# A change to a kernel

A Trainium2 kernel in raw Bass. Each change is traced through the code before it is run; then its result is given, and at the end why.

## The inputs

The reference program's inputs, by name, type and shape:

~~~text
x: float32 [8, 128, 256]
ctx_2048: float32 [8, 128, 256]
mask_BxS2_bk0: bool [8, 128]
L0_attn_W_attn: float32 [256, 768]
L0_attn_W_proj: float32 [256, 256]
L0_attn_lambda_q1: float32 [256]
L0_attn_lambda_k1: float32 [256]
L0_attn_lambda_q2: float32 [256]
L0_attn_lambda_k2: float32 [256]
L0_xattn_W_fc: float32 [256, 256]
L0_xattn_b_fc: float32 [256]
L0_xattn_W_q: float32 [256, 256]
L0_xattn_b_q: float32 [256]
L0_xattn_W_k: float32 [256, 256]
L0_xattn_b_k: float32 [256]
L0_xattn_W_v: float32 [256, 256, 1, 1]
L0_xattn_b_v: float32 [256]
L0_ffn_ln1_w: float32 [256]
L0_ffn_ln2_w: float32 [256]
L0_ffn_kv_d_w: float32 [256, 64]
L0_ffn_q_d_w: float32 [256, 64]
L0_ffn_k_u_w: float32 [64, 128]
L0_ffn_v_u_w: float32 [64, 256]
L0_ffn_q_u_w: float32 [64, 128]
L0_ffn_rope_k_w: float32 [256, 128]
L0_ffn_rope_q_w: float32 [64, 128]
L0_ffn_o_w: float32 [256, 256]
L0_ffn_sh_gate: float32 [256, 128]
L0_ffn_sh_up: float32 [256, 128]
L0_ffn_sh_down: float32 [128, 256]
L0_ffn_r_gate: float32 [7, 256, 128]
L0_ffn_r_up: float32 [7, 256, 128]
L0_ffn_r_down: float32 [7, 128, 256]
L0_ffn_router_w: float32 [256, 7]
L0_ffn_router_b: float32 [7]
L1_attn_Wq: float32 [256, 256]
L1_attn_Wk: float32 [256, 256]
L1_attn_Wv: float32 [256, 256]
L1_attn_Wo: float32 [256, 256]
L1_attn_gamma: float32 [16]
L1_attn_beta: float32 [16]
L1_ffn_router_w: float32 [64, 256]
L1_ffn_gate_up_proj: float32 [64, 128, 256]
L1_ffn_down_proj: float32 [64, 256, 64]
L1_ffn_shared_gate_w: float32 [64, 256]
L1_ffn_shared_up_w: float32 [64, 256]
L1_ffn_shared_down_w: float32 [256, 64]
L1_ffn_shared_expert_gate_w: float32 [1, 256]
~~~

## The kernel

This version passes the check below. Parts that the changes do not touch are left out, as marked.

~~~python
from contextlib import ExitStack
import numpy as np
import concourse.bass as bass
from concourse import mybir
F32 = mybir.dt.float32
BF16 = mybir.dt.bfloat16
F32R = mybir.dt.float32r
I32 = mybir.dt.int32
U8 = mybir.dt.uint8
ALU = mybir.AluOpType
ACT = mybir.ActivationFunctionType
AX_X = mybir.AxisListType.X
P = 128
NB = 8
D = 256
KC = D // P
NH = 16
# ... lines 18 to 22 left out
E0, E1 = 8, 65
# ... lines 24 to 26 left out
C_ID, C_TRI, C_NEG, C_COS, C_SIN, C_MASK, C_SEL, C_R = 0, 128, 256, 384, 512, 640, 644, 646
C_END = 646 + 16
WEIGHTS = {
# ... lines 30 to 33 left out
    "w1_qk": KC * 512, "w1_v": KC * D, "w1_o": KC * D, "w_rt1": KC * E1,
# ... lines 35 to 44 left out
def build(nc, t_in, out):
# ... lines 46 to 50 left out
    soft = dict(attn, mx=2, sub=2, exp=2, pt_ps=4, pt_a=3, pt_d=1)
# ... lines 52 to 56 left out
    ROUTE0 = Phase("route0", dict(rc=1, rt_ps=1, rt_sb=1, ht_m=1, ht_h=1, ht=1, lg_ps=1, lg_sb=1))
    RULE0 = Phase("rule0", dict(lg_e=1, r1=1, r2=1, r3=8, r4=1, r5=1, r6=1, cb=1, cbt_ps=2, cbt_sb=2), turns=1)
    MOE0 = Phase("moe0", dict(bst=8, bag=8, bve=2, bpw=2, x_out=8), turns=1)
    ATTN1 = Phase("attn1", dict(attn, **norm, fm_g=1, fm_b=1, fm_s=1, fm_c=1, fm_q=1, fm_v=1, fm_e=1, fm_p=1, fm_r=1, fm_y=1, yt_ps=1,
                                k_a=1, qk_a=1, sub=2, exp=2, ze=1, **proj))
    XATTN1 = Phase("xattn1", dict(common, s_ps=1, mxr=1, mx=1, exp=1, pt_ps=1, pt_a=1, pr_ps=1, rec=1, rv=1,
                                  z_sb=1, bst=1, bag=1, bve=1, bpw=1, x_out=1))
    ROUTE1 = Phase("route1", dict(rc=1, rt_ps=1, rt_sb=1, ht_m=1, ht_h=1, ht=1, lg_ps=1, lg_sb=1))
# ... lines 65 to 67 left out
    with ctx:
        def sb(name, shape, dt=F32):
            return ctx.enter_context(nc.sbuf_tensor(name, shape, dt))
        def sem(name):
            return ctx.enter_context(nc.semaphore(name))
# ... lines 73 to 81 left out
        CONST = sb("CONST", [P, C_END])
# ... lines 83 to 95 left out
        rcur, rtT = sb("rcur", [P, D]), sb("rtT", [P, KC, P])
# ... lines 97 to 104 left out
        PR = sb("PR", [P, NH, P])
# ... lines 106 to 126 left out
        lg0, lg1 = sb("lg0", [P, NB, E0]), sb("lg1", [P, NB, E1])
# ... lines 128 to 132 left out
        ex = sb("ex", [P, NB, E1])
        es = sb("es", [P, NB, 64])
        rsm = sb("rsm", [P, 4, NB])
        cbs0, cbs1 = sb("cbs0", [P, NB, E0]), sb("cbs1", [P, NB, E1])
        cbT = sb("cbT", [E1, NB, P])
# ... lines 138 to 140 left out
        wb = [lent(PR, k, NB * P) for k in range(2)]
# ... lines 142 to 149 left out
        T = [ctx.enter_context(nc.psum_tensor(f"T{k}", [P, 512], F32)) for k in range(2)]
        M = ctx.enter_context(nc.psum_tensor("M", [P, 512], F32))
# ... lines 152 to 154 left out
        ident = CONST[:, C_ID:C_ID + P]
        tri = CONST[:, C_TRI:C_TRI + P]
        names = sorted(Phase.total)
        sems = {n: sem("s_" + n) for n in names}
# ... lines 159 to 172 left out
        def wait(eng, ph, s, i, k=0, past=False):
            per = ph.fires.get(s, 0)
            if per == 0 and (k or not (isinstance(i, int) or past)):
                return
            if per == 0:
                i = 0
            v = ph.base.get(s, 0) + per * i + k
            if isinstance(v, int) and v <= 0:
                return
            eng.wait_ge(sems[s], v)
        s_apart = {"dve": sem("s_apart_dve"), "pool": sem("s_apart_pool"), "act": sem("s_apart_act")}
        def apart(eng, who):
            eng.sem_inc(s_apart[who], 1)
        def at(buf, i):
            return buf[:, i, :] if isinstance(i, int) else buf[:, bass.ds(i, 1), :]
# ... lines 188 to 193 stand in the diff
            return W["cols"][:, c:c + 1]
        XT_SCALE = {"mla0": 0, "route0": 2}
        QB, KB, FB = 4, 6, 8
        D0 = nc.dram_tensor("route0_w", (E0, NB * P), F32, kind="Internal").ap()
        D1 = nc.dram_tensor("route1_w", (E1, NB * P), F32, kind="Internal").ap()
        block = ctx.enter_context(nc.Block())
        MOES = {
            "moe0": dict(ph=MOE0, prev=ROUTE0, rule=RULE0, w=t_in["blocks0"], dram=D0, cols=E0, n=8, scale=0.125, u0=0, dmas=1),
            "moe1": dict(ph=MOE1, prev=ROUTE1, rule=RULE1, w=t_in["blocks1"], dram=D1, cols=E1, n=33, scale=1.0, u0=16, dmas=2),
        }
        BEFORE = {"moe0": 0, "moe1": MOES["moe0"]["n"] // 2 * MOES["moe0"]["dmas"]}
        def spread_in(name, k, slot):
            m = MOES[name]
            before = 16 * (BEFORE[name] - (slot == 0))
            return before + 16 * m["dmas"] * k if isinstance(k, int) else k * (16 * m["dmas"]) + before
# ... lines 209 to 212 left out
        def _(sp):
# ... lines 214 to 231 left out
            def moe(name, which):
# ... lines 233 to 237 left out
                def load_b(n, slot):
# ... lines 239 to 244 left out
                    else:
                        spread(E1 - 1 if first else n * 2 - 2, 0, 64)
                        spread(E1 - 1 if first else n * 2 - 1, 64, 64)
# ... lines 248 to 292 left out
        def walk(turn, eng, start=None, rule=None, experts=None, last=None):
            for name, chain in (("moe0", [ATTN0, XATTN0, MLA0]), ("moe1", [ATTN1, XATTN1])):
# ... lines 295 to 317 left out
        def _(pool):
# ... lines 319 to 331 left out
            def a0(ph, i):
                if "rms_p" in ph.fires:
                    power(ph, i, "rms_e", "rms_p", rms[:, 2:3], rms[:, 1:2])
            def low(ph, i):
                wait(pool, ph, "ht_m", i, 1)
                dst = HTl[:, :, i, :] if isinstance(i, int) else HTl[:, :, bass.ds(i, 1), :]
                apart(pool, "pool")
                pool.tensor_tensor(dst, rtT[:, :, :], xm[:, :, :], ALU.subtract).then_inc(sems["ht"], 1)
            def a1(ph, i, old):
                if ph in (ATTN1, XATTN1):
                    return
                wait(pool, ph, "k_sb" if ph is MLA0 else "k_a", i, 1)
                masked(ph, i, 0)
                if old and ph in (ATTN0, XATTN0):
                    d2(*old)
                masked(ph, i, 1)
            def e(ph, i):
                if ph is XATTN0:
# ... lines 350 to 354 left out
                    pool.tensor_tensor(at(X, i), at(X, i), R["bv"][:, :], ALU.add).then_inc(sems["xbv"], 1)
            def d2(ph, i):
                if "bve" in ph.fires:
                    power(ph, i, "bve", "bpw", rstd[:, :], bve[:, :])
                if ph is MLA0:
                    power(ph, i, "hms", "hpw", hrm[:, 2:3], hrm[:, 1:2])
                    wait(pool, ph, "hpw", i, 1)
                    apart(pool, "pool")
                    pool.tensor_tensor(at(H, i), z[:, :], hrm[:, 2:3].to_broadcast([P, D]), ALU.mult).then_inc(sems["hn"], 1)
# ... lines 364 to 370 left out
            def y(ph, i):
                if ph is ATTN1:
# ... lines 373 to 380 left out
                        pool.wait_ge(s_dn, n * 2 + (2 * b0 - 2))
                    pool.tensor_tensor(blkl[slot][:, :], blk[slot][:, :], blkm[:, :], ALU.subtract).then_inc(s_bl, 1)
                return split
            def start(m):
                splitter(m)(0, 0, 1)
            def experts(m, name):
                blocks(pool, m, splitter(m), lambda *a: None)
            def last(ph):
                for h in range(2):
                    wait(pool, ph, "bve", 0, h + 1)
# ... lines 391 to 396 stand in the diff
                    a1(*now, old)
                    y(*now)
                if after:
                    a0(*after)
                    e(*after)
                if router(old):
                    low(*router(old))
            walk(turn, pool, start, experts=experts, last=last)
        @block.scalar
        def _(act):
            act.wait_ge(s_cst, 16)
            def wait_src(ph, i):
                before = {"xattn0": ATTN0, "mla0": XATTN0, "attn1": MOE0, "xattn1": ATTN1}
# ... lines 410 to 413 left out
                if ph.name in before:
                    if ph is ATTN1:
                        act.wait_ge(sems["x_out"], MOE0.base["x_out"] + 1 + i)
                    else:
                        wait(act, before[ph.name], "x_out", i, 1)
            def router_tokens(ph, i):
                wait(act, MLA0, "hn", i, 1) if ph is ROUTE0 else wait(act, XATTN1, "x_out", i, 1)
                wait(act, ph, "rt_ps", i)
                apart(act, "act")
                act.activation(rcur[:, :], at(H if ph is ROUTE0 else X, i), ACT.Copy).then_inc(sems["rc"], 1)
            def router_xt(ph, i):
                wait(act, ph, "rt_ps", i, 1)
                wait(act, ph, "lg_ps", i)
# ... lines 427 to 433 stand in the diff
                wait(act, ph, "ht_m", i, 1)
                dst = HTh[:, :, i, :] if isinstance(i, int) else HTh[:, :, bass.ds(i, 1), :]
                apart(act, "act")
                act.activation(dst, xm[:, :, :], ACT.Copy).then_inc(sems["ht_h"], 1)
            def tokens(ph, i):
                wait_src(ph, i)
                wait(act, ph, "xt_ps", i)
                if "rms_e" in ph.fires:
                    wait(act, ph, "rms_e", i)
                    apart(act, "act")
                    act.activation(junk_a[:, :], at(X, i), ACT.Square,
                                   accum_out=rms[:, 0:1]).then_inc(sems["xc0"], 1)
                else:
                    apart(act, "act")
                    act.activation(xcur[:, :], at(X, i), ACT.Copy).then_inc(sems["xcur"], 1)
            def scaled(ph, i):
                if "rms_e" in ph.fires:
                    wait(act, ph, "rms_p", i, 1)
                    apart(act, "act")
                    act.activation(xcur[:, :], at(X, i), ACT.Copy,
                                   scale=rms[:, 2:3]).then_inc(sems["xcur"], 1)
            def a0(ph, i):
                if isinstance(i, int) and ph is XATTN0:
                    act.wait_ge(s_w["b"], NW["b"])
                wait(act, ph, "xt_ps", i, 1)
                src = M[:, 0:D].rearrange("p (k t) -> p k t", k=KC)
                if ph.name in XT_SCALE:
                    for k in range(KC):
                        ins = act.activation(xT[:, k, :], src[:, k, :], ACT.Copy, scale=col(XT_SCALE[ph.name] + k))
                    ins.then_inc(sems["xt_sb"], 1)
                else:
                    act.activation(xT[:, :, :], src, ACT.Copy).then_inc(sems["xt_sb"], 1)
            def a1(ph, i):
# ... lines 467 to 472 left out
                t0 = T[0][:, :].rearrange("p (k t) -> p k t", t=P)
                t1 = T[1][:, :].rearrange("p (k t) -> p k t", t=P)
                if ph is XATTN1:
                    return
                if ph is ATTN1:
                    return
                if ph in (ATTN0, XATTN0):
# ... lines 480 to 482 left out
                    if ph is ATTN0:
                        if first:
                            act.wait_ge(s_lam, 4)
                        act.activation(raw[:, :, :], t0[:, KC:2 * KC, :], ACT.Copy).then_inc(sems["k_a"], 1)
                        for r_, rows in enumerate(HALVES):
                            ins = act.activation(stat[rows, :, r_, :], t0[rows, 0:KC, :], ACT.Copy, scale=qscale[rows, 0:1])
# ... lines 489 to 498 left out
            def e(ph, i):
                if ph is XATTN0:
                    wait(act, ph, "rf_ps", i, 1)
                    t1 = T[1][:, :].rearrange("p (k t) -> p k t", t=P)
# ... lines 503 to 505 left out
                if ph is MLA0:
                    wait(act, ph, "lat_ps", i, 1)
                    wait(act, ph, "v_ps", i)
                    act.activation(latT[:, :], M[:, 256:256 + P], ACT.Copy).then_inc(sems["lat_sb"], 1)
                if ph is ATTN1:
# ... lines 511 to 513 left out
            def values(ph, i):
# ... lines 515 to 518 left out
                act.activation(dst, M[:, 256:512].rearrange("p (h d) -> p h d", h=NH), ACT.Copy).then_inc(sems["va_sb"], 1)
            def y(ph, i):
                if ph is ATTN1:
                    t1 = T[1][:, :].rearrange("p (k t) -> p k t", t=P)
# ... lines 523 to 525 left out
                    act.activation(raw[:, :, :], t1[:, 0:KC, :], ACT.Copy).then_inc(sems["k_a"], 1)
                    for r_, rows in enumerate(HALVES):
                        ins = act.activation(stat[rows, :, r_, :], t1[rows, KC:2 * KC, :], ACT.Copy)
                    ins.then_inc(sems["qk_a"], 1)
            def b(ph, i, h):
                if ph is XATTN1 and h:
                    return
                if ph is XATTN1:
                    wait(act, ph, "mx", i, 1)
                    wait(act, ph, "pt_ps", i)
                    act.activation(PR[:, 0, :], S[:, 0:P], ACT.Exp, scale=1.0 / 16, bias=mxm[:, 1:2], accum_out=recm[:, 0:1]).then_inc(sems["exp"], 1)
                    return
                wait(act, ph, "sub", i, h + 1)
                hs = slice(8 * h, 8 * h + 8)
                if ph is ATTN1:
                    wait(act, ph, "o_ps", i)
                    act.activation(PT[:, hs, :], SM[:, hs, :], ACT.Square, scale=0.25).then_inc(sems["exp"], 1)
                else:
                    wait(act, ph, "pt_ps", i)
                    act.activation(PR[:, hs, :], SM[:, hs, :], ACT.Exp,
                                   scale=1.0 if ph is ATTN0 else 0.25).then_inc(sems["exp"], 1)
            def root(ph, i):
                if ph is ATTN1:
                    wait(act, ph, "fm_e", i, 1)
                    act.activation(fms[:, 3, :], fms[:, 2, :], ACT.Sqrt).then_inc(sems["fm_p"], 1)
            def c(ph, i, part):
                if ph is XATTN1:
                    if part:
                        return
                    wait(act, ph, "pt_ps", i, 1)
                    act.activation(PT[:, 0, :], T[0][:, 0:P], ACT.Copy).then_inc(sems["pt_a"], 1)
                    return
                if ph is ATTN1:
                    return
                q = (0, 2, 3)[part]
                wait(act, ph, "pt_ps", i, q + 1)
                act.activation(PT[:, 4 * q:4 * q + 4, :], T[1 - q % 2][:, :], ACT.Copy).then_inc(sems["pt_a"], 1)
            def d1(ph, i):
                if "ot_ps" in ph.fires:
                    wait(act, ph, "ot_ps", i, 1)
                    act.activation(OT[:, :, :], M[:, 0:D], ACT.Copy).then_inc(sems["ot_sb"], 1)
            def rule(ph):
                if ph is RULE0:
                    n = E0
                    wait(act, ROUTE0, "lg_sb", NB)
                    act.activation(ex[:, :, 0:E0], lg0[:, :, :], ACT.Exp, scale=-1.0).then_inc(sems["lg_e"], 1)
                else:
                    n = E1
                    wait(act, ph, "r3", 0, 1)
                    act.activation(ex[:, :, 0:64], sel[:, :, :], ACT.Exp)
                    act.activation(ex[:, :, 64:65], lg1[:, :, 64:65], ACT.Exp, scale=-1.0).then_inc(sems["lg_e"], 1)
                for h, bank in enumerate((OB, T[1])):
                    wait(act, ph, "cbt_ps", 0, h + 1)
                    act.activation(cbT[0:n, 4 * h:4 * h + 4, :], bank[0:n, :].rearrange("e (b t) -> e b t", b=4),
                                   ACT.Copy).then_inc(sems["cbt_sb"], 1)
            def splitter(m):
                b0 = m["u0"] // 2
                def split(n, slot, k):
# ... lines 584 to 586 left out
                    act.activation(blkh[slot][:, :], blkm[:, :], ACT.Copy).then_inc(s_bh, 1)
# ... lines 588 to 590 left out
            def experts(m, name):
                def hidden_high(half, u):
                    act.wait_ge(s_hm, u + 1)
                    if not isinstance(u, int) or u >= 2:
                        act.wait_ge(s_dn, u - 1)
                    act.activation(hidh[half][:, :], hidm[half][:, :], ACT.Copy).then_inc(s_hh, 1)
                def unit(half, u, slot, k):
                    act.wait_ge(s_gu, u + 1)
                    if not isinstance(u, int) or u >= 2:
                        act.wait_ge(s_hid, u - 1)
                    act.activation(sil[half][:, :], T[half][:, :], ACT.Silu).then_inc(s_sil, 1)
# ... lines 602 to 607 stand in the diff
                    a1(*now)
                    y(*now)
                if before:
                    c(*before, 0)
                    b(*before, 1)
                if after and after[0] is not ATTN1:
                    tokens(*after)
                if router(old):
                    router_tokens(*router(old))
                if now and now[0] is not ATTN1:
                    values(*now)
                if before:
                    c(*before, 1)
                if router(old):
                    router_xt(*router(old))
                if before:
                    c(*before, 2)
                if after:
                    scaled(*after)
                    a0(*after)
                if now and now[0] is not ATTN1:
# ... lines 629 to 631 left out
                if now and now[0] is ATTN1:
# ... lines 633 to 635 left out
                if before:
                    d1(*before)
                if router(old):
                    high(*router(old))
            walk(turn, act, start, rule, experts)
        @block.vector
        def _(dve):
            dve.wait_ge(s_cst, 16)
            dve.tensor_copy(identb[:, :], ident).then_inc(s_init, 1)
# ... lines 645 to 661 left out
            def a0(ph, i):
                if "rms_e" in ph.fires:
                    wait(dve, ph, "xc0", i, 1)
                    wait(dve, ph, "rms_p", i)
                    dve.tensor_scalar(rms[:, 1:2], rms[:, 0:1], 1.0 / D, EPS, ALU.mult, ALU.add).then_inc(sems["rms_e"], 1)
            def reference_features(ph, i):
                if ph is XATTN0:
                    wait(dve, ph, "rn_ps", i, 1)
                    wait(dve, ph, "xbv", i, 1)
                    dve.tensor_tensor(at(X, i), M[:, 0:D], at(X, i), ALU.add).then_inc(sems["x_ref"], 1)
            def a1(ph, i):
                if ph is MLA0:
                    for s, tb, cc, dst in ((1, T[1], C_SIN, rope2), (0, T[0], C_COS, rope1)):
                        wait(dve, ph, "qk_ps" if s == 0 else "rot_ps", i, 1)
                        dve.tensor_tensor(dst[:, :, :], tb[:, :].rearrange("p (k t) -> p k t", t=P),
                                          CONST[:, cc:cc + P].unsqueeze(1).to_broadcast([P, 2 * KC, P]),
                                          ALU.mult).then_inc(sems["rope_a" if s == 0 else "rope_b"], 1)
                    wait(dve, ph, "rope_a", i, 1)
                    wait(dve, ph, "rope_b", i, 1)
                    wait(dve, ph, "mv_sb", i)
                    wait(dve, ph, "s_ps", i)
                    dve.tensor_tensor(raw[:, :, :], rope1[:, KC:2 * KC, :], rope2[:, KC:2 * KC, :],
                                      ALU.add).then_inc(sems["k_sb"], 1)
                    for r_, rows in enumerate(HALVES):
                        ins = dve.tensor_tensor(stat[rows, :, r_, :], rope1[rows, 0:KC, :], rope2[rows, 0:KC, :], ALU.add)
                    ins.then_inc(sems["q_sb"], 1)
            def bits(ph, i):
                wait(dve, ph, "rt_sb", i, 1)
                wait(dve, ph, "ht_h", i)
                wait(dve, ph, "ht", i)
                dve.tensor_scalar(xm[:, :, :].bitcast(I32), rtT[:, :, :].bitcast(I32), HIGH, None,
                                  ALU.bitwise_and).then_inc(sems["ht_m"], 1)
            def logits(ph, i):
                wait(dve, ph, "lg_ps", i, 1)
# ... lines 696 to 702 stand in the diff
                src = T[0][:, :].rearrange("p (h d) -> p h d", d=HD)
                def g(c_):
                    return R["gb"][:, c_ * HD:c_ * HD + HD].unsqueeze(1).to_broadcast([P, 2 * NH, HD])
                def per_head(k):
                    return fms[:, k, :].unsqueeze(2).to_broadcast([P, 2 * NH, HD])
                if part == 0:
                    wait(dve, ph, "qk_ps", i, 1)
                    wait(dve, ph, "fm_q", i)
                    wait(dve, ph, "yt_ps", i)
# ... lines 712 to 719 left out
                if part == 1:
# ... lines 721 to 724 left out
                if part == 2:
# ... lines 726 to 755 left out
            def rule1(ph):
                wait(dve, ROUTE1, "lg_sb", NB)
                for i in range(NB):
                    dve.max(m8[:, i, :], lg1[:, i, 0:64]).then_inc(sems["r1"], 1)
                wait(dve, ph, "r1", 0, NB)
                for i in range(NB):
                    ins = dve.match_replace(rep1[:, i, :], m8[:, i, :], lg1[:, i, 0:64], -3e38)
                ins.then_inc(sems["r2"], 1)
                dve.tensor_tensor(sel[:, :, :], lg1[:, :, 0:64], m8[:, :, 0:1].to_broadcast([P, NB, 64]),
# ... lines 765 to 767 left out
                dve.tensor_tensor(sel[:, :, :], lg1[:, :, 0:64], rep1[:, :, :], ALU.not_equal).then_inc(sems["r4"], 1)
# ... lines 769 to 779 left out
            def b(ph, i, h, after):
                if ph is XATTN1:
                    if h:
                        return
                    if isinstance(i, int) and i == 0:
                        wait(dve, ph, "sub", i)
                    wait(dve, ph, "s_ps", i, 1)
                    wait(dve, ph, "exp", i)
                    dve.tensor_reduce(mxm[:, 0:1], S[:, 0:P], AX_X, ALU.max).then_inc(sems["mxr"], 1)
                    wait(dve, ph, "mxr", i, 1)
                    dve.tensor_scalar(mxm[:, 1:2], mxm[:, 0:1], -1.0 / 16, None, ALU.mult).then_inc(sems["mx"], 1)
                    return
                hs = slice(8 * h, 8 * h + 8)
                s_in = S[:, 1024 * h:1024 * h + 1024].rearrange("p (h t) -> p h t", h=8)
                wait(dve, ph, "s_ps", i, h + 1)
                if ph is ATTN1:
                    wait(dve, ph, "exp", i)
                    dve.tensor_tensor(SM[:, hs, :], s_in, tri.unsqueeze(1).to_broadcast([P, 8, P]),
                                      ALU.mult).then_inc(sems["sub"], 1)
                    return
                dve.tensor_reduce(mx[:, hs], s_in, AX_X, ALU.max).then_inc(sems["mx"], 1)
                if h and after:
                    reference_features(*after)
                wait(dve, ph, "mx", i, h + 1)
                wait(dve, ph, "exp", i)
                dve.tensor_tensor(SM[:, hs, :], s_in, mx[:, hs].unsqueeze(2).to_broadcast([P, 8, P]),
                                  ALU.subtract).then_inc(sems["sub"], 1)
            def c(ph, i, part):
                if ph is XATTN1:
                    if part:
                        return
                    wait(dve, ph, "exp", i, 1)
                    wait(dve, ph, "z_sb", i)
                    dve.reciprocal(recm[:, 1:2], recm[:, 0:1]).then_inc(sems["rec"], 1)
                    wait(dve, ph, "rec", i, 1)
                    v = VALID[:, i:i + 1] if isinstance(i, int) else VALID[:, bass.ds(i, 1)]
                    dve.tensor_tensor(recm[:, 2:3], recm[:, 1:2], v, ALU.mult).then_inc(sems["rv"], 1)
                    return
                if part == 0:
                    if ph is not ATTN1:
                        wait(dve, ph, "pt_ps", i, 2)
                        dve.tensor_copy(PT[:, 4:8, :], T[0][:, :]).then_inc(sems["pt_d"], 1)
                    return
                ob = OB[:, 0:NH * (HD + 1)].rearrange("p (h d) -> p h d", h=NH)
                wait(dve, ph, "o_ps", i, 1)
                den = ob[:, :, HD:HD + 1]
                if ph is ATTN1:
                    dve.tensor_scalar(mx[:, :], den, EPS, None, ALU.add).then_inc(sems["ze"], 1)
                    wait(dve, ph, "ze", i, 1)
                    den = mx[:, :]
                dve.reciprocal(rec[:, :], den).then_inc(sems["rec"], 1)
                wait(dve, ph, "rec", i, 1)
                wait(dve, ph, "z_sb", i)
                dve.tensor_tensor(O[:, :].rearrange("p (h d) -> p h d", h=NH), ob[:, :, 0:HD],
                                  rec[:, :].unsqueeze(2).to_broadcast([P, NH, HD]), ALU.mult).then_inc(sems["o_sb"], 1)
            def layernorm(ph, i):
# ... lines 836 to 843 left out
                dve.tensor_scalar(at(X, i), z[:, :], bag[:, 0:1], rstd[:, 0:1], ALU.subtract, ALU.mult).then_inc(sems["x_out"], 1)
            def d2(ph, i):
                wait(dve, ph, "x_out", i)
                if ph is XATTN0:
                    wait(dve, ph, "o_sb", i, 1)
                    dve.tensor_tensor(z[:, :], O[:, :], at(X, i), ALU.add).then_inc(sems["z_sb"], 1)
                elif ph is XATTN1:
                    wait(dve, ph, "pr_ps", i, 1)
                    wait(dve, ph, "rv", i, 1)
                    dve.scalar_tensor_tensor(z[:, :], in0=OB[:, 0:D], scalar=recm[:, 2:3], in1=at(X, i),
                                             op0=ALU.mult, op1=ALU.add).then_inc(sems["z_sb"], 1)
                elif ph is ATTN0:
                    wait(dve, ph, "pr_ps", i, 1)
                    dve.scalar_tensor_tensor(z[:, :], in0=OB[:, 0:D], scalar=OUT0, in1=at(X, i),
                                             op0=ALU.mult, op1=ALU.add).then_inc(sems["z_sb"], 1)
                elif ph is MLA0:
                    wait(dve, ph, "pr_ps", i, 1)
                    wait(dve, ph, "hn", i)
                    dve.tensor_tensor(z[:, :], OB[:, 0:D], at(X, i), ALU.add).then_inc(sems["z_sb"], 1)
                    wait(dve, ph, "z_sb", i, 1)
                    dve.tensor_tensor(at(X, i), z[:, :], at(X, i), ALU.add).then_inc(sems["xh"], 1)
# ... lines 865 to 869 left out
                else:
                    wait(dve, ph, "pr_ps", i, 1)
                    dve.tensor_tensor(z[:, :], OB[:, 0:D], at(X, i), ALU.add).then_inc(sems["z_sb"], 1)
# ... lines 873 to 885 left out
            def experts(m, name):
                ub = [M, OB]
# ... lines 888 to 934 left out
                        dve.tensor_scalar(X[:, i, :], S[:, i * D:i * D + D], bag8[:, i, 0:1], rstd8[:, i:i + 1],
                                          ALU.subtract, ALU.mult).then_inc(sems["x_out"], 1)
            def turn(now, before, after, old):
                if now:
                    a1(*now)
                if before:
                    c(*before, 0)
                if after:
                    a0(*after)
                if after:
# ... lines 945 to 956 stand in the diff
                if before and before[0] is not ATTN1:
                    c(*before, 1)
                if after:
                    feature_map(*after, 2)
                if now:
                    b(*now, 1, after)
                if before:
                    d2(*before)
            walk(turn, dve, start, rule, experts, last)
        @block.tensor
        def _(pe):
# ... lines 968 to 970 left out
            def over_k(out_, lhsT, rhs):
                for k in range(KC):
                    ins = mm(out_, lhsT(k), rhs(k), start=(k == 0), stop=(k == KC - 1))
                return ins
            def a0(ph, i):
                wait(pe, ph, "xcur", i, 1)
                wait(pe, ph, "va_sb", i)
                wait(pe, ph, "xt_sb", i)
                for k in range(KC):
                    ins = pe.transpose(M[:, k * P:k * P + P], xcur[:, k * P:k * P + P], ident)
                ins.then_inc(sems["xt_ps"], 1)
            def a1(ph, i):
                first = isinstance(i, int) and i == 0
                t0 = T[0][:, :].rearrange("p (k t) -> p k t", t=P)
                t1 = T[1][:, :].rearrange("p (k t) -> p k t", t=P)
                if ph is ATTN1:
                    return
                wait(pe, ph, "xt_sb", i, 1)
                if ph is XATTN1:
                    cx = CTXT[:, :, i, :] if isinstance(i, int) else CTXT[:, :, bass.ds(i, 1), :]
                    wait(pe, ph, "exp", i)
# ... lines 992 to 1000 left out
                if ph is ATTN0:
# ... lines 1002 to 1004 left out
                    for c in range(4):
                        ins = over_k(t0[:, c, :], lambda k: w[:, k, c * P:c * P + P], lambda k: xT[:, k, :])
                    ins.then_inc(sems["qk_ps"], 1)
                if ph is XATTN0:
                    wait(pe, ph, "rf_sb", i, 1)
                    for k in range(KC):
                        ins = pe.transpose(M[:, k * P:k * P + P], rT[:, k, :], ident)
                    ins.then_inc(sems["rn_ps"], 1)
                    for n, wn in enumerate(("wx_q", "wx_k")):
                        w = wv(wn)
                        for c in range(KC):
                            ins = over_k(t0[:, KC * n + c, :], lambda k: w[:, k, c * P:c * P + P], lambda k: rT[:, KC * n + k, :])
# ... lines 1017 to 1019 left out
                if ph is MLA0:
                    kx, kr, up = wv("wm_kx"), wv("wm_kr"), wv("wm_up", 3)
                    for c in range(KC):
                        over_k(t1[:, KC + c, :], lambda k: kr[:, k, c * P:c * P + P], lambda k: xT[:, k, :])
# ... lines 1024 to 1034 left out
                    mm(M[:, 256:512], latT[:, :], up[:, 2, :]).then_inc(sems["v_ps"], 1)
                    return
                src = rT[:, KC:2 * KC, :] if ph is XATTN0 else xT[:, :, :]
                over_k(M[:, 256:512], lambda k: src[:, k, :], lambda k: v[:, k, :]).then_inc(sems["v_ps"], 1)
            def e(ph, i):
                first = isinstance(i, int) and i == 0
                if ph is XATTN0:
# ... lines 1042 to 1044 left out
                    w, t1 = wv("wx_fc"), T[1][:, :].rearrange("p (k t) -> p k t", t=P)
                    cx = CTXT[:, :, i, :] if isinstance(i, int) else CTXT[:, :, bass.ds(i, 1), :]
                    for c in range(KC):
                        over_k(t1[:, KC + c, :], lambda k: w[:, k, c * P:c * P + P], lambda k: cx[:, k])
                    wait(pe, ph, "xt_sb", i, 1)
                    for c in range(KC):
                        ins = over_k(t1[:, c, :], lambda k: w[:, k, c * P:c * P + P], lambda k: xT[:, k, :])
                    ins.then_inc(sems["rf_ps"], 1)
                if ph is MLA0:
# ... lines 1054 to 1057 left out
                    over_k(M[:, 256:256 + P], lambda k: lt[:, k, :], lambda k: xT[:, k, :]).then_inc(sems["lat_ps"], 1)
                if ph is ATTN1:
# ... lines 1060 to 1064 left out
                    over_k(T[0][:, :], lambda k: xT[:, k, :], lambda k: w[:, k, :]).then_inc(sems["qk_ps"], 1)
                    over_k(M[:, 256:512], lambda k: xT[:, k, :], lambda k: v[:, k, :]).then_inc(sems["v_ps"], 1)
            def y(ph, i):
                if ph is ATTN1:
                    wait(pe, ph, "fm_y", i, 1)
                    y = fm1[:, :, :].rearrange("p h d -> p (h d)")
                    for c in range(4):
                        ins = pe.transpose(T[1][:, c * P:c * P + P], y[:, c * P:c * P + P], ident)
                    ins.then_inc(sems["yt_ps"], 1)
            def b(ph, i, js):
                if ph is XATTN1:
                    return
                wait(pe, ph, "mv_sb", i, js[0] // 2 + 1)
                if ph is MLA0:
                    wait(pe, ph, "q_sb", i, 1)
                    if isinstance(i, int) and i == 0:
                        pe.wait_ge(s_init, 2)
                else:
                    wait(pe, ph, "qk_a", i, 1)
                wait(pe, ph, "sub", i)
                if ph is ATTN1 and isinstance(i, int):
                    wait(pe, MOE0, "x_out", 0, NB)
                for j in js:
                    c, r = j // 2, j % 2
                    bank = S[:, 512 * j:512 * j + 512]
                    if ph is MLA0:
                        mm(bank, identb[:, :], negb[:, :].unsqueeze(1).to_broadcast([P, 4, P]), stop=False)
                    ins = mm(bank, stat[:, c, r, :], mv[:, c, :, :], start=ph is not MLA0)
                    if j % 2:
# ... lines 1094 to 1103 stand in the diff
                    wait(pe, ph, "pt_a", i, 1)
                    wait(pe, ph, "z_sb", i)
                    mm(OB[:, 0:D], PT[:, 0, :], cx).then_inc(sems["pr_ps"], 1)
                    return
                def pv(q):
                    if q == 0:
                        wait(pe, ph, "z_sb", i)
                        wait(pe, ph, "va_sb", i, 1)
                    if ph is ATTN1:
                        wait(pe, ph, "exp", i, q // 2 + 1)
# ... lines 1114 to 1122 left out
                def pt(q):
                    if q % 2 == 0:
                        wait(pe, ph, "exp", i, q // 2 + 1)
# ... lines 1126 to 1129 left out
                    for h in range(4):
                        ins = pe.transpose(T[1 - q % 2][:, h * P:h * P + P], PR[:, 4 * q + h, :], ident)
                    ins.then_inc(sems["pt_ps"], 1)
                if ph is ATTN1:
                    pv(2 * part)
                    pv(2 * part + 1)
                elif part == 0:
# ... lines 1137 to 1140 left out
                elif part == 1:
# ... lines 1142 to 1154 left out
            def d1(ph, i, after):
                if "ot_ps" not in ph.fires:
                    return
                if after:
# ... lines 1159 to 1162 left out
                    if ph2 is ATTN1:
                        wait(pe, ph2, "va_sb", i2, 1)
                wait(pe, ph, "o_sb", i, 1)
                for k in range(KC):
                    ins = pe.transpose(M[:, k * P:k * P + P], O[:, k * P:k * P + P], ident)
                ins.then_inc(sems["ot_ps"], 1)
            def d2(ph, i):
                if "ot_ps" not in ph.fires:
                    return
                w = wv({"attn0": "w0_o", "mla0": "wm_o", "attn1": "w1_o"}[ph.name])
                wait(pe, ph, "ot_sb", i, 1)
                over_k(OB[:, 0:D], lambda k: OT[:, k, :], lambda k: w[:, k, :]).then_inc(sems["pr_ps"], 1)
            def rule(ph):
# ... lines 1176 to 1178 left out
                for i in range(NB):
                    bank = (OB, T[1])[i // 4]
                    ins = pe.transpose(bank[0:cbs.shape[2], i % 4 * P:i % 4 * P + P], cbs[:, i, :], ident)
                    if i % 4 == 3:
                        ins.then_inc(sems["cbt_ps"], 1)
            def stages(m):
                u0, ub = m["u0"], [M, OB]
# ... lines 1186 to 1190 left out
                def gate_up(half, u, slot, n):
# ... lines 1192 to 1198 left out
                    for g, bank in ((1, ub[half]), (0, T[half])):
# ... lines 1200 to 1214 left out
            def residual(ph, j):
                wait(pe, ph, "exp", 0)
                wait(pe, ph, "sub", 0)
                wait(pe, MLA0 if ph is ROUTE0 else XATTN1, "xh" if ph is ROUTE0 else "x_out", 2 * j + 2)
                mm(S[:, 512 * j:512 * j + 512], ident, X[:, 2 * j:2 * j + 2, :], stop=False, skip_group_check=True)
            def start(m):
                prev = m["prev"]
                residual(prev, 3)
# ... lines 1223 to 1225 left out
                wait(pe, prev, "lg_sb", NB)
                stages(m)[0](0, m["u0"], 0, 0)
            def experts(m, name):
# ... lines 1229 to 1238 left out
                        down(1 - half, j * 4 + (u0 + 1 + k), (0, 1, 1, 0)[k])
                if n_blocks % 2 == 0:
                    u = u0 + 2 * (n_blocks - 1)
                    gate_up(0, u, 1, n_blocks - 1)
                    down(1, u - 1, 0)
                    gate_up(1, u + 1, 1, n_blocks - 1)
                    down(0, u, 1)
                    down(1, u + 1, 1)
                else:
# ... lines 1248 to 1257 stand in the diff
                if isinstance(i, int) and i == 0:
# ... lines 1259 to 1267 stand in the diff
                if early:
                    a0(*after)
                if before:
                    c(*before, now, 0)
                if early:
                    e(*after)
                elif now:
                    b(*now, (0,))
                if rt:
                    router_xt(*rt, now)
                if before:
                    c(*before, now, 1)
                if early:
                    if now:
                        b(*now, (0, 1))
                    if before:
                        d1(*before, after)
                    if now:
                        b(*now, (2, 3))
                else:
                    if now:
                        b(*now, (1,))
                    if rt:
                        logits(*rt)
                    if before and before[0] is not ATTN1:
                        c(*before, now, 2)
                    if rt:
                        wait(pe, rt[0], "lg_sb", rt[1], 1)
                    if after:
                        a0(*after)
# ... lines 1298 to 1305 left out
                if before:
                    if not early:
                        d1(*before, after)
                    d2(*before)
                if rt and not now:
                    for j in ((0, 1) if before else (2,)):
                        residual(rt[0], j)
            walk(turn, pe, start, rule, experts)
def constants():
# ... lines 1315 to 1321 left out
    emb = np.concatenate([ang, ang], axis=-1).T
# ... lines 1323 to 1332 left out
def kernel(**inputs):
# ... lines 1334 to 1362 left out
    for n, name in enumerate(["L0_ffn_ln1_w", "L0_ffn_ln2_w", "L0_xattn_b_q", "L0_xattn_b_k", "L0_xattn_b_fc"]):
        cols[:, 2 * n:2 * n + 2] = a[name].reshape(KC, P).T
# ... lines 1365 to 1374 left out
    shared = block(np.concatenate([a["L1_ffn_shared_gate_w"].T, none], axis=1),
                   np.concatenate([a["L1_ffn_shared_up_w"].T, none], axis=1),
                   np.concatenate([a["L1_ffn_shared_down_w"].T, none.T], axis=0))
    blocks1 = np.stack([shared] + [
        block(np.concatenate([gu[e, :64].T, gu[e + 1, :64].T], axis=1),
              np.concatenate([gu[e, 64:].T, gu[e + 1, 64:].T], axis=1),
              np.concatenate([dn[e].T, dn[e + 1].T], axis=0)) for e in range(0, 64, 2)])
    arrays = {
        "x": a["x"], "ctx": a["ctx_2048"], "ctxT": a["ctx_2048"].reshape(-1, D).T,
# ... lines 1384 to 1388 left out
        "wx_fc": chunks(a["L0_xattn_W_fc"].T), "wx_q": chunks(a["L0_xattn_W_q"].T), "wx_k": chunks(a["L0_xattn_W_k"].T),
        "wx_v": chunks(a["L0_xattn_W_v"].reshape(D, D).T),
# ... lines 1391 to 1393 left out
        "w1_qk": chunks(np.concatenate([a["L1_attn_Wq"].T, a["L1_attn_Wk"].T], axis=1)),
        "w1_v": chunks(a["L1_attn_Wv"].T), "w1_o": chunks(a["L1_attn_Wo"].T),
        "w_rt1": chunks(np.concatenate([a["L1_ffn_router_w"].T, a["L1_ffn_shared_expert_gate_w"].T], axis=1)),
# ... lines 1397 to 1406 left out
~~~

## The check

Each version is built for the chip and then run in the instruction-level simulator with its race detector on. The run must end, and the outputs must be finite and agree with the reference within bounds. A version can fail by a data race, a semaphore race, a deadlock, NaN or inf, wrong values, a read of memory that it has not written, or a refusal by the build. The simulator fills memory that was never written with NaN and refuses most reads of bytes that still belong to an earlier tile.

## Change 1, to the kernel above

~~~diff
--- before.py
+++ after.py
@@ -188,6 +188,10 @@
         def router(old):
             if old and old[0] in (MLA0, XATTN1):
                 return (ROUTE0 if old[0] is MLA0 else ROUTE1, old[1])
+        def router_bank(ph):
+            return M if ph is ROUTE0 else T[1]
+        def readout(before, old):
+            return bool(before and before[0] is XATTN1) or bool(old and old[0] is XATTN1)
         def wv(n, k=KC):
             return W[n][:, :].rearrange("p (k n) -> p k n", k=k)
         def col(c):
@@ -391,6 +395,14 @@
                     pool.tensor_tensor(rstd8[:, 4 * h:4 * h + 4], bve8[:, 4 * h:4 * h + 4], neghalf[:, 0:4],
                                        ALU.pow).then_inc(sems["bpw"], 1)
             def turn(now, before, after, old):
+                if readout(before, old):
+                    if old and old[0] is ATTN1:
+                        d2(*old)
+                    if before:
+                        d2(*before)
+                    if router(old):
+                        low(*router(old))
+                    return
                 if old and not (now and now[0] in (ATTN0, XATTN0)):
                     d2(*old)
                 if now:
@@ -427,7 +439,7 @@
                 wait(act, ph, "ht_m", i)
                 wait(act, ph, "ht", i)
                 for k in range(KC):
-                    ins = act.activation(rtT[:, k, :], M[:, k * P:k * P + P], ACT.Copy,
+                    ins = act.activation(rtT[:, k, :], router_bank(ph)[:, k * P:k * P + P], ACT.Copy,
                                          scale=col(XT_SCALE["route0"] + k) if ph is ROUTE0 else 1.0)
                 ins.then_inc(sems["rt_sb"], 1)
             def high(ph, i):
@@ -602,6 +614,21 @@
                     hidden_high(half, u)
                 blocks(act, m, splitter(m), unit)
             def turn(now, before, after, old):
+                if readout(before, old):
+                    if after:
+                        tokens(*after)
+                    if before:
+                        c(*before, 0)
+                    if router(old):
+                        router_tokens(*router(old))
+                    if after:
+                        a0(*after)
+                    if now:
+                        b(*now, 0)
+                    if router(old):
+                        router_xt(*router(old))
+                        high(*router(old))
+                    return
                 if after and after[0] is ATTN1:
                     tokens(*after)
                 if now:
@@ -696,7 +723,7 @@
                 if ph is ROUTE0:
                     dve.tensor_tensor(at(lg0, i), M[:, 256:256 + E0], R["rb"][:, :], ALU.add).then_inc(sems["lg_sb"], 1)
                 else:
-                    dve.tensor_copy(at(lg1, i), M[:, 256:256 + E1]).then_inc(sems["lg_sb"], 1)
+                    dve.tensor_copy(at(lg1, i), T[1][:, 256:256 + E1]).then_inc(sems["lg_sb"], 1)
             def feature_map(ph, i, part):
                 if ph is not ATTN1:
                     return
@@ -945,12 +972,19 @@
                     feature_map(*after, 0)
                 if before and before[0] is ATTN1:
                     c(*before, 1)
-                if now and now[0] is XATTN1:
-                    b(*now, 0, after)
+                if readout(before, old):
+                    if now:
+                        b(*now, 0, after)
+                    if before:
+                        d2(*before)
+                    if router(old):
+                        bits(*router(old))
+                        logits(*router(old))
+                    return
                 if router(old):
                     bits(*router(old))
                     logits(*router(old))
-                if now and now[0] is not XATTN1:
+                if now:
                     b(*now, 0, after)
                 if after:
                     feature_map(*after, 1)
@@ -1094,10 +1128,11 @@
                         ins.then_inc(sems["s_ps"], 1)
             def c(ph, i, now, part):
                 if ph is XATTN1:
-                    if part:
+                    if part == 0:
+                        wait(pe, ph, "exp", i, 1)
+                        pe.transpose(T[0][:, 0:P], PR[:, 0, :], ident).then_inc(sems["pt_ps"], 1)
+                    if part != 1:
                         return
-                    wait(pe, ph, "exp", i, 1)
-                    pe.transpose(T[0][:, 0:P], PR[:, 0, :], ident).then_inc(sems["pt_ps"], 1)
                     cx = CTX[:, i, :] if isinstance(i, int) else CTX[:, bass.ds(i, 1), :]
                     if isinstance(i, int):
                         pe.wait_ge(s_ctx, 16)
@@ -1248,10 +1283,11 @@
                     down(1, u0 + 2 * n_blocks - 1, 0)
             def router_xt(ph, i, now):
                 wait(pe, ph, "rc", i, 1)
+                wait(pe, ph, "lg_sb", i)
                 if now:
                     wait(pe, now[0], "va_sb", now[1], 1)
                 for k in range(KC):
-                    ins = pe.transpose(M[:, k * P:k * P + P], rcur[:, k * P:k * P + P], ident)
+                    ins = pe.transpose(router_bank(ph)[:, k * P:k * P + P], rcur[:, k * P:k * P + P], ident)
                 ins.then_inc(sems["rt_ps"], 1)
             def logits(ph, i):
                 n, g = (E0, "d") if ph is ROUTE0 else (E1, "e")
@@ -1259,9 +1295,26 @@
                     pe.wait_ge(s_w[g], NW[g])
                 w = wv("w_rt0" if ph is ROUTE0 else "w_rt1")
                 wait(pe, ph, "rt_sb", i, 1)
-                over_k(M[:, 256:256 + n], lambda k: rtT[:, k, :], lambda k: w[:, k, :]).then_inc(sems["lg_ps"], 1)
+                over_k(router_bank(ph)[:, 256:256 + n], lambda k: rtT[:, k, :], lambda k: w[:, k, :]).then_inc(sems["lg_ps"], 1)
             def turn(now, before, after, old):
                 early, rt = after and after[0] is ATTN1, router(old)
+                if readout(before, old):
+                    if now:
+                        a1(*now)
+                    if before:
+                        c(*before, now, 0)
+                    if after:
+                        a0(*after)
+                    if rt:
+                        router_xt(*rt, None)
+                    if before:
+                        c(*before, now, 1)
+                    if rt:
+                        logits(*rt)
+                    if rt and not now:
+                        for j in ((0, 1) if before else (2,)):
+                            residual(rt[0], j)
+                    return
                 if now:
                     a1(*now)
                     y(*now)
~~~

### Trace

1. The diff, hunk by hunk.
 - `router_bank(ph)` gives M for ROUTE0 and T[1] for ROUTE1. `readout(before, old)` is true when either is XATTN1.
 - Pool `turn`: a readout branch runs d2(old) for ATTN1, d2(before), then low(old). Touches bve, rstd, HTl, `bpw`, `ht`.
 - Scalar `router_xt` reads `router_bank(ph)[:, 0:256]`.
 - Scalar `turn`: a readout branch reorders tokens, c, router_tokens, a0, b, router_xt, high.
 - Vector `logits` reads `T[1][:, 256:321]` for ROUTE1.
 - Vector `turn`: in readout, b(now), d2(before), bits, logits, return. Elsewhere b(now) follows the router work.
 - PE `c` for XATTN1 splits: part 0 transposes PR into T[0], part 1 makes `pr_ps` in OB.
 - PE `router_xt` gains `wait(pe, ph, "lg_sb", i)` and writes the chosen bank; `logits` likewise.
 - PE `turn`: a readout branch.

2. Which turns take the branch. The chain is ATTN1 0..7, XATTN1 0..7 (A0..A7, X0..X7). The pipeline is taken as after=i+1, now=i, before=i-1, old=i-2; the body of `walk` is left out. The turn (now X0, before A7, after X1, old A6) is ordinary. The first readout turn is (X1, X0, X2, A7), a middle one (X4, X3, X5, X2), then (none, X7, none, X6) and (none, none, none, X7). In the moe0 chain readout is always false.

3. Is a helper lost in the branch? On PE, `y` acts only for ATTN1, `e` only for XATTN0, MLA0 and ATTN1, `b` opens with `if ph is XATTN1: return`, and d1 and d2 return without `ot_ps`. XATTN1's printed additions do not include it. On the scalar engine c parts 1 and 2 and b with h=1 return for XATTN1, and `scaled` needs `rms_e`. `values` and lines 467 to 472 are partly left out; no `va_sb` is printed among XATTN1's additions. On Vector, a1 acts for MLA0, feature_map returns unless ATTN1, and b with h=1 returns. Pool's a1, y and e do nothing for XATTN1. Nothing printed is lost.

4. Pool d2 count. Formerly each item was done as old. The ordinary turn does d2(A6). The first readout turn does d2(A7) then d2(X0); the next has old=X0, not ATTN1, and does d2(X1). The turn with before=X7 does d2(X7); the final one does none. `bpw` gets eight from ATTN1 and eight from XATTN1, none doubled.

5. Can Vector and Pool block each other? Vector runs d2(before) then bits(old); `bits` raises `ht_m`. Pool runs d2(before), fed by `bve`, then low, which waits `ht_m`. The orders agree. Had Pool kept low first, Vector's normalisation would wait on `bpw` behind `ht_m`; the moved d2 avoids that. The layernorm's call site is left out, but this order serves a call at the end of d2. At the boundary, A7's power is first in Pool's readout turn, before anything that needs X0.

6. The middle turn (now X4, before X3, after X5, old X2), counts relative to base.
 - PE a1(X4): `xt_sb` 5 came last turn, `exp` 4 came last turn; raises `s_ps` 5. c(X3,0): `exp` 4; raises `pt_ps` 4.
 - ACT tokens(X5) waits A5's `x_out` and `xt_ps` 5, both past; raises `xcur` 6. PE a0(X5) proceeds and raises `xt_ps` 6.
 - ACT c(X3) waits `pt_ps` 4, raises `pt_a` 4. router_tokens(X2) waits `x_out` 3, from Vector's d2(X2) last turn, and `rt_ps` 2; raises `rc` 3.
 - PE router_xt(X2): `rc` 3, `lg_sb` 2, both reachable; raises `rt_ps` 3. c(X3,1): `pt_a` 4, `z_sb` 3; raises `pr_ps` 4.
 - Vector c(X3) has `exp` 4; b(X4) has `s_ps` 5, raises `mx` 5. ACT a0(X5), then b(X4) on `mx` 5, raises `exp` 5.
 - ACT router_xt(X2): `rt_ps` 3, `lg_ps` 2, `ht_m` 2, `ht` 2; raises `rt_sb` 3. PE logits raises `lg_ps` 3.
 - Vector d2(X3) on `pr_ps` 4, Pool's power, `x_out` 4; bits(X2) on `rt_sb` 3 raises `ht_m` 3; logits on `lg_ps` 3 raises `lg_sb` 3. ACT high and Pool low finish.
 No cycle.

7. Is T[1] free for the router? Its ATTN1 use is the `yt_ps` transposes, read by the scalar `y`, which ends with `qk_a`. PE `b` for A7 has `wait(pe, ph, "qk_a", i, 1)` before any XATTN1 router turn. Within ROUTE1, transposes follow `lg_sb` i, so Vector has left the bank; PE logits follows `rt_sb` i+1, so the scalar engine has left it; Vector reads after `lg_ps`. The Trainium skill's PSUM page says two engines on the same bank and quadrant collide even at different columns, and these waits cover the whole bank. For i=0 `lg_sb` resolves to its base, ROUTE0's total, already met.

8. Flags in T[1]. Logits starts a group with k=0 after the transposes. The start clears bits, not data (PSUM page), and the transposes were already consumed. 321 columns fit 512.

9. Does M lose a needed wait? The ordinary branch put `lg_sb` before a0(after) because logits lay in M. In readout, M holds only a0's transposes: `xt_sb` guards them. A7's d1 also used M, and PE d2(A7) waited `ot_sb` in the turn before. The dropped `va_sb` wait concerned M's upper half, which XATTN1's router no longer touches.

10. The split of `c`. May c(X4,0) write T[0] while ACT reads X3's? PE's c(X3,1) waited `pt_a` 4 the turn before. May ACT overwrite PT while PE reads it for X2? ACT c(X3) waits `pt_ps` 4, issued after the X2 matmul, and the tensor-engine page has MATMULs completing in program order. OB is guarded by `z_sb` i; for X0 the base covers A7's read. PR: ACT b(X4) waits `pt_ps` 4, the X3 transpose.

11. Other reuse. `recm[:, 0:1]` for X4 is written by ACT after `mx` 5; Vector's reciprocal for X3 precedes that, and Vector itself waited on `rec`. xT for X5 is written after `xt_ps` 6, issued after PE a1(X4) read xT. rcur waits `rt_ps` i; rtT waits `lg_ps`, `ht_m` and `ht`; xm waits `ht_h` and `ht`. rstd for X3 is written only after `bve` 4, behind X2's `x_out` on Vector.

12. Tail. With before=X7, `residual` 0 and 1 need all `exp` and `x_out` 4, both available: c(X7,0) already needed the last exp. The final turn does residual 2, as before. `start` waits `lg_sb` NB before gate_up; T[0] was released by `pt_a`, M by `xt_sb`. The rule transposes into T[1] only after combine weights derived from all logits, though its exact waits are left out.

13. ROUTE0 gains only the `lg_sb` i wait. PE's ordinary turn already waited that count after the previous item's logits, so it cannot block. Vector's changed b order affects only the X0 and earlier turns: router(old) is empty for A6, so it is unchanged there.

14. Weighing. The riskiest new access is ROUTE1's transpose into T[1] beside Vector's logits read; `wait(pe, ph, "lg_sb", i)` closes it. The count of Pool's powers and the cross-engine order also agree. The remaining risk sits in left-out waits, such as when lent buffers are refilled for moe1. The forecast is a pass.

Verdict before the run: it passes the check (chance of passing: 86 in 100).

### Result

The version passed the check.

## Why change 1 passed

A near version deadlocked:

~~~text
DeadlockException: Deadlock detected!
simulate(): machine quiescent with 6 timeline(s) still parked — deadlock:
  Core 0: DVE waits for PL, PL waits for DVE.
  The program has branches, so an instruction said to be still to come may never run.
  Core 0: DVE is stuck at I-2866 (TensorScalarPtr, kernel.py:863): s_bpw (Sem101) is 27 and must be >= 28. PL I-542 (TensorTensor, kernel.py:335) adds 1 on each pass of its loop, and PL is stuck in that loop at I-546; 5 more instructions would add to it.
[cut]
~~~

From that version to this one:

~~~diff
--- before.py
+++ after.py
@@ -396,4 +396,12 @@
                                        ALU.pow).then_inc(sems["bpw"], 1)
             def turn(now, before, after, old):
+                if readout(before, old):
+                    if old and old[0] is ATTN1:
+                        d2(*old)
+                    if before:
+                        d2(*before)
+                    if router(old):
+                        low(*router(old))
+                    return
                 if old and not (now and now[0] in (ATTN0, XATTN0)):
                     d2(*old)
~~~

The fragile place is Pool's order against Vector's. In a readout turn Vector runs `d2(*before)` and only then `bits(*router(old))`. The near run has a `TensorScalarPtr` waiting for `s_bpw` >= 28, likely the normalisation that writes `at(X, i)`. The `ht_m` that Pool's `low` awaits therefore comes after the power for `before`.

In this version Pool's readout branch calls `d2(*before)` ahead of `low(*router(old))`, in the same turn, so the power is issued first. `if old and old[0] is ATTN1: d2(*old)` supplies A7's power once, and X items are not repeated.

The near version lacked that branch. Its Pool turn did `d2(*old)`, then `low(*router(old))`, leaving the power for `before` to the next turn. By the printed order, the turn with old X0 and before X1 closes the cycle: Vector needs X1's `bpw`, while Pool sits in `low(X0)` on `ht_m`, which Vector raises afterwards. The message fits: `s_bpw` is 27 and needs 28, DVE and PL wait for each other, and PL's adder I-542 stands before its stuck I-546. It does not name the semaphore PL waits on; `ht_m` is likely. The rule, in-order queues with waits crossing, comes from code and message. The pass is the simulator's; a chip run is not run.

The trace in hindsight. The forecast was right. Step 5 decided it: "the moved d2 avoids that", and step 4 supplied the matching count of powers. Step 5 describes the hazard briefly; the near version's precise fault is that Pool's power for `before` came a whole turn late, after `low` for `old`. Step 14 ranked the `T[1]` access as riskiest, while the near run shows the Pool order was a real breaking point; that is a ranking, not a wrong fact. Steps 2, 3, 5 and 12 lean on left-out lines (the body of `walk`, parts of the phase tables, the layernorm call, the rule's waits). The result settles, for the simulator, the doubts about refilled lent buffers and those waits.

To carry over. When a change moves one engine's consumer of a cross-engine result ahead of other work in a pipelined turn, check that the producing engine issues that result in the same turn before any wait on the consumer's later work, and that items at the phase boundary are produced exactly once.
